# A change to a kernel

A Trainium2 kernel in raw Bass. Each change is traced through the code before it is run; then its result is given, and at the end why.

## The inputs

From the reference program:

~~~python
kernel_name = 'mk_gnn_resnorm_d4_gnn_r16_336a2b'
~~~

The reference program's inputs, by name, type and shape:

~~~text
x: float32 [6250, 64]
src: int32 [206250]
dst: int32 [206250]
edge_attr_64: float32 [206250, 64]
L0_gnn_W1: float32 [64, 64]
L0_gnn_b1: float32 [64]
L0_gnn_W2: float32 [64, 64]
L0_gnn_b2: float32 [64]
L1_gnn_We1: float32 [192, 128]
L1_gnn_be1: float32 [128]
L1_gnn_We2: float32 [128, 64]
L1_gnn_be2: float32 [64]
L1_gnn_Wn1: float32 [128, 128]
L1_gnn_bn1: float32 [128]
L1_gnn_Wn2: float32 [128, 64]
L1_gnn_bn2: float32 [64]
L2_gnn_W_key: float32 [64, 64]
L2_gnn_b_key: float32 [64]
L2_gnn_W_query: float32 [64, 64]
L2_gnn_b_query: float32 [64]
L2_gnn_W_value: float32 [64, 64]
L2_gnn_b_value: float32 [64]
L2_gnn_W_skip: float32 [64, 64]
L2_gnn_b_skip: float32 [64]
~~~

## The kernel

This version passes the check below. Parts that the changes do not touch are left out, as marked.

~~~python
import concourse.bass as bass
from concourse import mybir
from contextlib import ExitStack
N = 6250
E = 206250
D = 64
H = 128
P = 128
NB = -(-N // P)
NP = NB * P
FULL = N // NB
REST = N - FULL * NB
# ... lines 13 to 22 left out
PAIRS_N = (NB - 1) // 2
NS = NB - PAIRS_N
# ... lines 25 to 30 left out
NC = NB // CH
# ... lines 32 to 44 left out
SEQ = 2 * NC - 1
PLACES = PAIRS_N * SEQ + NC
EPS = 1e-5
DEG_EPS = 1e-8
def build(nc, x, src, dst, feat, W1, b1, W2, b2, We1, be1, We2, be2, Wn1, bn1, Wn2, bn2,
# ... lines 50 to 59 left out
    with ctx:
# ... lines 61 to 76 left out
        nat_rows = nc.dram_tensor("nat_rows", (PAIRS_N, WT * P), bf16, kind="Internal").ap()
# ... lines 78 to 155 left out
        dstn = sb("dstn", [P, PAIRS_N * WT], bf16)
# ... lines 157 to 173 left out
        before = carve(87, NB * WT, bf16)
# ... lines 175 to 183 left out
        natT = carve(19.5, PAIRS_N * P, bf16, WT)
# ... lines 185 to 394 left out
        def later(w, c, n):
            return not isinstance(w, int) or w * NC + c >= n
# ... lines 397 to 411 left out
        def blocks(eng, body, turns=2):
            if turns == 3:
                for u in range(7):
                    body(u, u % 3, u // 2, u % 2 == 0, first=u == 0)
                with eng.Fori(1, (NB - 1) // 6) as i:
# ... lines 417 to 422 left out
            with eng.Fori(2, NB // 2 + 1) as i:
                body(i * 2 - 1, 1)
                body(i * 2, 0)
        def place(j, q):
            if isinstance(j, int) and j == PAIRS_N:
                return "slots", q
            return ("natural" if q % 2 else "slots"), q // 2
        def earlier(j, odd, q, back):
            return (j, odd, q - back) if q >= back else (j - 1, 1 - odd, SEQ + q - back)
        def count_at(j, q):
            return j * SEQ + (q + 1)
# ... lines 434 to 437 left out
        def slot_position(j, c):
            return c if isinstance(j, int) and j == PAIRS_N else 2 * c
        def pairs(eng, body):
            body(0, 0, first=True)
            body(1, 1)
            with eng.Fori(1, PAIRS_N // 2) as i:
                body(i * 2, 0)
                body(i * 2 + 1, 1)
            body(PAIRS_N, 0)
        def free_again(eng, signal, j, kind, c):
            ring, n = (4, NC) if kind == "slots" else (3, NCH)
            if c >= ring:
                eng.wait_ge(signal, count_at(j, slot_position(j, c - ring) if kind == "slots" else 2 * (c - ring) + 1))
            elif not isinstance(j, int) or j > 0:
                last = c + ring if c + ring < n else c
                eng.wait_ge(signal, j * SEQ + ((2 * last if kind == "slots" else 2 * last + 1) + 1 - SEQ))
        @block.sync
        def _(sp):
# ... lines 456 to 498 left out
            sp.dma_start(nat_rows.rearrange("w (t p) -> t w p", t=WT), natT.rearrange("t (w p) -> t w p", w=PAIRS_N))\
# ... lines 500 to 539 left out
            def slots(k):
# ... lines 541 to 549 left out
                def load(j, kept, between=True):
                    n = j * 2 + (0 if kept else 1)
                    for c in range(NC):
                        if not isinstance(n, int) or n > 0:
# ... lines 554 to 566 left out
                def load_slots(j, c):
                    free_again(sp, pre_made, j, "slots", c)
                    if not isinstance(j, int) or j > 0 or c >= 4:
# ... lines 570 to 580 left out
                def load_natural(j, n, first):
                    free_again(sp, pre_made, j, "natural", n)
# ... lines 583 to 592 left out
                def load_pair(j, before=None):
                    first = sp.value_load(start_i[0:1, bass.ds(j + NS, 1)], min_val=0, max_val=E - WE)
                    for q in range(SEQ):
                        kind, c = place(j, q)
                        if kind == "slots":
# ... lines 598 to 602 left out
                if k == 4:
                    load_pair(0)
                    with sp.Fori(1, PAIRS_N) as j:
                        load_pair(j, j - 1)
                    for c in range(NC):
                        load_slots(PAIRS_N, c)
                    store_pair(PAIRS_N - 1)
                    sp.wait_ge(zb_kept, NS)
                    sp.dma_start(acc[k][PAIRS_N * P:NS * P, :], ystage[:, :]).then_inc(y_stored, 16)
                else:
                    load(0, True, False)
                    load(0, False, False)
                    with sp.Fori(1, PAIRS_N) as j:
                        load(j, True)
                        load(j, False)
                    load(PAIRS_N, True)
                    store(PAIRS_N - 1, False)
                    store(PAIRS_N, True)
                sp.wait_ge(y_stored, 16 * NB * (m + 1))
                sp.dma_start(AG[:, 0:NB * w_], nodes(acc[k][0:NP, :])).then_inc(agg_in, 16)
            def general(k):
# ... lines 624 to 632 left out
                if k == 4:
                    ftv = feat.rearrange("(p t) f -> p t f", p=EP)
                    with sp.Fori(0, ET) as t:
# ... lines 636 to 649 left out
            for k in range(4, 7):
# ... lines 651 to 658 left out
                if k in FAST:
                    with sp.If(fast):
                        (slots if k in SLOT_PASSES else product)(k)
# ... lines 662 to 673 left out
        def _(pool):
# ... lines 675 to 693 left out
            def general(k):
# ... lines 695 to 701 left out
                with pool.Fori(0, ET) as t:
# ... lines 703 to 719 left out
                def body(w, odd, j, kept, first=False):
                    for c in range(NC):
                        i = (c + odd) % 3
                        pool.wait_ge(msg_res, w * NC + (PLACES + c + 1))
                        pool.tensor_tensor(hid3[i][:, 2 * n:3 * n], hid3[i][:, n:2 * n], upper3[i][:, n:2 * n], ALU.subtract)\
                            .then_inc(msg_lo, 1)
# ... lines 726 to 759 left out
            def fetch(w, c):
                h = c % 2
                first = pool.value_load(start_i[0:1, bass.ds(w, 1)], min_val=0, max_val=E - WE)
                if not isinstance(w, int) or w > 0 or c >= 2:
# ... lines 764 to 768 left out
            def fetch_rows(w, odd):
                pool.wait_ge(srow_made, w + 1)
                if not isinstance(w, int) or w >= 2:
# ... lines 772 to 774 left out
            def put_features(w, odd, more=True):
                for c in range(FCH):
# ... lines 777 to 781 left out
                    for t in range(FT):
                        n = c * FT + t
                        i = n % LIVE
                        if not isinstance(w, int) or w > 0 or n >= LIVE:
# ... lines 786 to 802 left out
            with pool.Fori(1, NS // 2) as i:
# ... lines 804 to 808 left out
            def gather_sources():
# ... lines 810 to 812 left out
                def body(j, odd, first=False, more=True):
                    for n in range(NCH):
                        if n >= 3:
                            pool.wait_ge(q_added, j * NCH + (n - 2))
                        elif not first:
                            pool.wait_ge(q_added, j * NCH + (n + 1 - 3))
                        if n == 0:
                            pool.wait_ge(gidx_in, j * 16 + 16)
                        pool.nop(nofuse=True)
                        for t in range(TN):
                            tile = n * TN + t
                            if not first or n > 0:
                                pool.wait_ge(q_in[t], j * (NCH * 16) + n * 16)
                                pool.nop(nofuse=True)
                            pool.indirect_dma_start(qgot[n % 3][:, slot_of[t] * P:(slot_of[t] + 1) * P], None, tab_src[4],
                                                    bass.IndirectOffsetOnAxis(ap=gidx[odd][:, tile:tile + 1].bitcast(u32), axis=0))\
                                .then_inc(q_in[t], 16)
                        if n == 1 and more:
                            fetch_sources(j + 1, 1 - odd)
# ... lines 832 to 836 left out
                with pool.Fori(1, PAIRS_N // 2 - 1) as i:
                    body(i * 2, 0)
                    body(i * 2 + 1, 1)
                body(PAIRS_N - 2, 0)
                body(PAIRS_N - 1, 1, more=False)
# ... lines 842 to 851 left out
        def _(pe):
# ... lines 853 to 930 left out
            def edge_pass(k):
                w = W_TAB[k]
                with pe.Fori(0, ET) as t:
# ... lines 934 to 946 left out
            def place_edges():
# ... lines 948 to 991 left out
                def body(w, odd, last=None):
                    if last is None or last < NB:
                        count_before(w, odd)
                    if not isinstance(w, int) or w >= 3:
                        rows_of(w - 3)
                    if last is None or last < NB:
                        add_tiles_before(w, odd)
                    if not isinstance(w, int) or 1 <= w <= NB:
                        ranks_of(w - 1)
                    if not isinstance(w, int) or 2 <= w <= NB + 1:
                        fill_slots(w - 2, odd)
                pe.wait_ge(dstn_made, 1)
                for w in range(PAIRS_N):
# ... lines 1005 to 1010 left out
                with pe.Fori(0, (NB - 3) // 2) as i:
# ... lines 1012 to 1044 left out
                def body(w, odd, first=False):
                    for c in range(NC):
                        counts(w, c, first)
                        if c >= 2:
                            add_rows(w, c - 2, odd)
                        elif not first:
                            add_rows(w - 1, NC + c - 2, 1 - odd)
# ... lines 1052 to 1054 left out
            def turn_chunk(c):
                if not isinstance(c, int) or c > 0:
# ... lines 1057 to 1062 left out
            def hidden_chunk(c):
                if not isinstance(c, int) or c > 0:
# ... lines 1065 to 1070 left out
            def by_source(k):
# ... lines 1072 to 1101 left out
                with pe.Fori(1, NC) as o:
                    chunk(o)
            def by_target():
# ... lines 1105 to 1125 left out
                with pe.Fori(1, NC) as g:
# ... lines 1127 to 1135 left out
            def edge_pairs():
                pe.wait_ge(splits_lo, 2 * NC)
                def transpose_features(j, odd, q):
                    kind, c = place(j, q)
                    if kind == "slots":
# ... lines 1141 to 1145 left out
                    if not isinstance(j, int) or j + q > 0:
# ... lines 1147 to 1150 left out
                def meet(j, odd, q):
# ... lines 1152 to 1155 left out
                    if not isinstance(j, int) or j > 0 or q >= 2:
                        j2, _, q2 = earlier(j, odd, q, 2)
                        kind2, c2 = place(j2, q2)
                        if kind2 == "slots":
# ... lines 1160 to 1163 left out
                    for b in range(CH if kind == "slots" else TN):
                        cut = slice(b * P, (b + 1) * P)
                        to = at + place_of[b] * P
                        if kind == "slots":
# ... lines 1168 to 1172 left out
                        for s in range(3):
                            table = dsplit[:, bass.ds(j * (3 * H) + (s * H + (0 if kind == "slots" else NS * 3 * H)), H)]
                            nc.tensor.matmul(PS[:, to:to + P], (selp[c % 4] if kind == "slots" else seln[c % 3])[:, cut], table,
                                             start=kind == "natural" and s == 0 and b < 2, stop=False, skip_group_check=True)
                    for b in range(CH if kind == "slots" else TN):
                        to = at + place_of[b] * P
                        half, n = (half_of[b], pair_of[b]) if kind == "slots" else (b % 2, b // 2)
# ... lines 1180 to 1183 left out
                def add_up(j, odd, q):
                    kind, c = place(j, q)
                    if kind == "slots":
# ... lines 1187 to 1196 left out
                    end = (NC if kind == "slots" else NCH) - 1
# ... lines 1198 to 1201 left out
                def later_pair(j, n):
                    return not isinstance(j, int) or j >= n
                def body(j, odd, first=False):
                    for q in range(NC if isinstance(j, int) and j == PAIRS_N else SEQ):
                        transpose_features(j, odd, q)
                        for lag, part in ((2, meet), (4, add_up)):
                            if q >= lag or not first:
                                part(*earlier(j, odd, q, lag))
                pairs(pe, body)
                for q in range(NC - 2, NC):
                    meet(PAIRS_N, 0, q)
                    add_up(PAIRS_N, 0, q - 2)
                for q in range(NC - 2, NC):
                    add_up(PAIRS_N, 0, q)
            def slots(k):
# ... lines 1217 to 1257 left out
                def body(w, odd, j, kept, first=False):
                    for c in range(NC):
                        meet(w, c, odd, j, kept)
                        if c >= 2:
                            add_up(w, c - 2, odd)
                        elif not first:
                            add_up(w - 1, NC + c - 2, (odd - 1) % turns)
# ... lines 1265 to 1267 left out
            def fast_or_general(k):
                with pe.If(fast):
                    if k == 4:
                        edge_pairs()
                    else:
                        (slots if k in SLOT_PASSES else by_source)(k)
# ... lines 1274 to 1300 left out
        def _(act):
# ... lines 1302 to 1332 left out
            def gates():
                with act.Fori(0, ET) as t:
                    act.wait_ge(gate_in, t + 1)
                    nc.scalar.activation(msg[:, 0:D], msg[:, 0:D], ACT.Sigmoid).then_inc(gate_out, 1)
            def place_edges():
# ... lines 1338 to 1379 left out
                def body(w, odd, last=None):
                    if last is None or last < NB:
                        keep_totals(w, odd)
                        repeat_pay(w, odd)
                    if not isinstance(w, int) or w >= 3:
                        keep_rows(w - 3)
                    if last is None or last < NB:
                        keep_before(w)
                    if not isinstance(w, int) or 1 <= w <= NB:
                        keep_rank(w - 1, 1 - odd)
                    if not isinstance(w, int) or 2 <= w <= NB + 1:
                        keep_slots(w - 2)
                act.wait_ge(natT_made, 1)
                nc.scalar.activation(natT[:, :], PS[0:WT, 0:PAIRS_N * P], ACT.Copy).then_inc(natT_kept, 1)
                for w in range(3):
                    body(w, w % 2)
                with act.Fori(0, (NB - 3) // 2) as i:
# ... lines 1397 to 1400 left out
            def make_counts():
# ... lines 1402 to 1407 left out
                def body(w, odd, n, last=False):
                    reused = not isinstance(n, int) or n > 0
                    for c in range(NC):
                        if c == 2 and not last:
                            repeat_slots(w + 1, 1 - odd)
                        if c == 0 and reused:
                            act.wait_ge(cnt_stored[odd], n * 32)
                            act.wait_ge(y_made, w - 1)
                        act.wait_ge(ct_made, w * NC + (c + 1))
                        nc.scalar.activation(ctw[odd][:, c * CH * P:(c + 1) * CH * P], PS[:, unit_slot(2 * c)], ACT.Copy)\
                            .then_inc(ct_kept, 1)
                        if c in ON_A:
                            act.wait_ge(cs_made, w * NC + (c + 1))
                            nc.scalar.activation(csw[odd][:, c * CH * P:(c + 1) * CH * P], PS[:, unit_slot(2 * c + 1)], ACT.Copy)\
                                .then_inc(cs_kept, 1)
# ... lines 1423 to 1426 left out
                with act.Fori(1, NB // 2) as i:
# ... lines 1428 to 1430 left out
            def split_first(table, of, to, g):
                nc.scalar.activation(to[:, chunk_of(g), 0, :], of, ACT.Copy).then_inc(hi_made, 1)
            def split_second(table, of, to, g):
                act.wait_ge(res_made, table * NC + g + 1)
                nc.scalar.activation(to[:, chunk_of(g), 1, :], of, ACT.Copy).then_inc(mid_made, 1)
            def parts_of(tile, w):
                return tile[:, 0:NB * 3 * w].rearrange("p (b s f) -> p b s f", b=NB, s=3)
            def layer0():
                e1, y1, e2 = parts_of(esplit, D + 1), parts_of(psplit2, D), parts_of(esplit, D)
                for g in range(NC + 1):
                    if g < NC:
                        act.wait_ge(grp_made, g + 1)
                        split_first(0, ysum3[:, chunk_of(g), :], e1, g)
                    if g > 0:
                        split_second(0, ysum3[:, chunk_of(g - 1), :], e1, g - 1)
                F3 = Fc.rearrange("p (b f) -> p b f", b=CH)
                for c in range(NC):
                    act.wait_ge(xT_made, c + 1)
                    if c > 0:
                        act.wait_ge(lin_made, c)
                    nc.scalar.activation(XTc[0:D + 1, :], PS[0:D + 1, 2048:2048 + CH * P], ACT.Copy).then_inc(xT_copied, 1)
                    act.wait_ge(lin_kept, c + 1)
                    split_first(1, F3, y1, c)
                    split_second(1, F3, y1, c)
                for g in range(NC):
                    act.wait_ge(grp_made, NC + g + 1)
                    split_first(2, ysum3[:, chunk_of(g), 0:D], e2, g)
                    split_second(2, ysum3[:, chunk_of(g), 0:D], e2, g)
            def product():
                e6, t6 = parts_of(esplit, D), ptab.rearrange("p (b f) -> p b f", b=NB)
                act.wait_ge(ptab_in, 16)
                for g in range(NC + 1):
                    if g < NC:
                        split_first(3, t6[:, chunk_of(g), :], e6, g)
                    if g > 0:
                        split_second(3, t6[:, chunk_of(g - 1), :], e6, g - 1)
            def slots(k):
                m = SLOT_PASSES.index(k)
                w_ = W_TAB[k]
                turns = TURNS[k]
                hid_, upper_ = (hid, upper) if k == 4 else (hid3, upper3)
                act.wait_ge(lin_kept_q, UNITS["l1pq"] * (m + 1))
                for i, (tb, sp_, wd, rest) in enumerate(((NV.rearrange("p b f -> p (b f)"), qsplit, H, qrest), (dtab, dsplit, w_, dtab))):
                    if i == 1:
                        act.wait_ge(dtab_in, 16 * (m + 1))
                    t3 = tb[:, 0:NB * wd].rearrange("p (b f) -> p b f", b=NB)
                    r3 = rest[:, 0:NB * wd].rearrange("p (b f) -> p b f", b=NB)
                    s3 = sp_[:, 0:NB * 3 * wd].rearrange("p (b s f) -> p b s f", b=NB, s=3)
                    with act.Fori(0, NC) as c:
                        nc.scalar.activation(s3[:, bass.ds(c * CH, CH), 0, :], t3[:, bass.ds(c * CH, CH), :], ACT.Copy)\
                            .then_inc(splits_hi, 1)
                    with act.Fori(0, NC) as c:
                        act.wait_ge(splits_res, c + (1 + NC * (2 * m + i)))
                        nc.scalar.activation(s3[:, bass.ds(c * CH, CH), 1, :], r3[:, bass.ds(c * CH, CH), :], ACT.Copy)\
                            .then_inc(splits_mid, 1)
                if k == 4:
                    return edge_pairs()
                def messages(w, c, odd):
                    i = (c + odd) % turns
                    n = CH * w_
                    act.wait_ge(pre_made, w * NC + (PLACES + c + 1))
                    if later(w, c, turns):
                        act.wait_ge(agg_made, w * NC + (PLACES + c + 1 - turns))
                    pre3 = PS[:, i * 1024:i * 1024 + CH * P].rearrange("p (j f) -> p j f", j=CH)
                    nc.scalar.activation(hid_[i][:, 0:n].rearrange("p (j f) -> p j f", j=CH), pre3[:, :, 0:D], ACT.Sigmoid)\
                        .then_inc(gate_made, 1)
                def first_part(w):
                    if later(w, 0, 1):
                        act.wait_ge(zb_kept, w + NS)
                    act.wait_ge(agg_made, w * NC + (PLACES + 4))
                    nc.scalar.activation(y0[:, 0:3 * w_], PS[:, 3072:3072 + 3 * w_], ACT.Copy).then_inc(za_kept, 1)
                def body(w, odd, j, kept, first=False):
                    for c in range(NC):
                        messages(w, c, odd)
                    first_part(w)
                blocks(act, body, turns)
            def edge_pairs():
                def keep_features(j, odd, q):
                    n = (4 if place(j, q)[0] == "slots" else TN // 2) * P
                    act.wait_ge(fT_made, count_at(j, q))
# ... lines 1511 to 1521 stand in the diff
                            act.wait_ge(agg_made, count_at(j, q) - 2)
                        nc.scalar.activation(hid[i][:, 0:CH * H], PS[:, i * 1024:i * 1024 + CH * H], ACT.Relu).then_inc(pre_free, 1)
                    else:
                        act.wait_ge(q_added, naturals_at(j, c))
                        nc.scalar.activation(hid[i][:, 0:TN * H], hid[i][:, 0:TN * H], ACT.Relu).then_inc(relu_made, 1)
                def store_hots(j, odd, q):
                    kind, c = place(j, q)
                    if kind == "slots":
                        act.wait_ge(sel_made, count_at(j, q))
                        act.nop(nofuse=True)
                        act.dma_start(hots[bass.ds(j, 1), c, :, :].rearrange("a p n -> p (a n)"), hotp[c % 4]).then_inc(hots_put[c % 4], 16)
# ... lines 1533 to 1547 stand in the diff
                with act.If(fast):
                    if k in SLOT_PASSES:
                        slots(k)
                    else:
                        product()
                if k == 5:
                    with act.If(1 - fast):
                        gates()
            load_windows(act, dst, dstw)
            place_edges()
            make_counts()
            act.wait_ge(flag_ready, 1)
            fast = act.value_load(flag_i[0:1, 0:1], min_val=0, max_val=1)
            with act.If(fast):
                layer0()
            with act.If(1 - fast):
                linear("l0a")
            linear("l0b")
            norm(0)
            linear("l1pq", NV)
            fast_or_general(4)
            node_mlp()
            norm(1)
            linear("l2", NV)
            fast_or_general(5)
            norm(2)
            act.wait_ge(std_in, 4)
            nc.scalar.activation(st[:, TMP, :], st[:, SUM, :], ACT.Sqrt, bias=epsc[:, 1:2]).then_inc(std_out, 1)
            fast_or_general(6)
            norm(4)
        @block.vector
        def _(dve):
            done = [0]
            def step(ins):
                done[0] += 1
                ins.then_inc(dve_step, 1)
                dve.wait_ge(dve_step, done[0])
            V = nc.vector
            step(V.memset(st[:, :, :], 0.0))
            step(V.memset(gcol[:, :], 0))
            step(V.memset(XA[:, :, D:D + 1], 1.0))
            def per_node(row, w):
                return st[:, row, :].rearrange("p (b a) -> p b a", a=1).to_broadcast((P, NB, w))
            def units(name, f):
                wo = D if UNITS[name] == 7 else H
                for u in range(UNITS[name]):
                    bs_ = unit_blocks(name, u)
                    dve.wait_ge(lin_made, units_before[name] + u + 1)
                    at = (3072 + u % 2 * 512) if name == "l1h" else (2048 + u % 2 * 1024)
                    o = PS[:, at:at + len(bs_) * wo].rearrange("p (b f) -> p b f", f=wo)
                    f(slice(bs_[0], bs_[-1] + 1), o).then_inc(lin_kept, 1)
                dve.wait_ge(lin_kept, units_before[name] + UNITS[name])
            def copy_turned_sums():
                for i in range(STEPS):
                    dve.wait_ge(aT_made, i + 1)
                    at = (i + 1) % 2 * 1024
                    V.tensor_copy(AT[:, i * GROUP * P:(i + 1) * GROUP * P], PS[:, at:at + GROUP * P]).then_inc(aT_copied, 1)
            def fold_weights():
                dve.wait_ge(fold_made, 1)
                V.tensor_copy(we2T[:, :], PS[0:D, 0:H]).then_inc(fold_kept, 1)
                dve.wait_ge(fold_made, 2)
                V.tensor_copy(wfold[:, :], PS[:, 512:512 + H]).then_inc(fold_kept, 1)
                V.tensor_tensor(wn1x[:, :], wn1x[:, :], PS[0:D + 2, 1024:1024 + H], ALU.add).then_inc(fold_kept, 1)
            norms = [0]
            def root():
                norms[0] += 1
                dve.wait_ge(std_out, norms[0])
            def layer_norm(to=None):
                step(V.tensor_reduce(st[:, SUM, :], XR[:, :, :], AX.X, ALU.add))
                step(V.tensor_scalar(st[:, SUM, :], st[:, SUM, :], 1.0 / D, None, ALU.mult))
                step(V.tensor_tensor(XR[:, :, :], XR[:, :, :], per_node(SUM, D), ALU.subtract))
                step(V.tensor_tensor(NV[:, :, 0:D], XR[:, :, :], XR[:, :, :], ALU.mult))
                V.tensor_reduce(st[:, VAR, :], NV[:, :, 0:D], AX.X, ALU.add).then_inc(std_in, 1)
                root()
                step(V.reciprocal(st[:, TMP, :], st[:, TMP, :]))
                step(V.tensor_tensor(XR if to is None else to, XR[:, :, :], per_node(TMP, D), ALU.mult))
            def inverse(to, of, step, at=slice(0, NB)):
                step(V.tensor_scalar(st[:, TMP, at], st[:, of, at], 1.0, None, ALU.max))
                step(V.reciprocal(st[:, TMP, at], st[:, TMP, at]))
                step(V.tensor_scalar(st[:, to, at], st[:, of, at], 0.0, None, ALU.is_gt))
# ... lines 1628 to 1646 left out
            def edge_pass(k):
# ... lines 1648 to 1651 left out
                with dve.Fori(0, ET) as t:
# ... lines 1653 to 1779 left out
                def body(w):
                    if w < NB:
                        match_classes(w, w % 2)
                    if 1 <= w <= NB:
                        spread_classes(w - 1, (w - 1) % 2)
                        pick_before(w - 1, (w - 1) % 2)
                    if 2 <= w <= NB + 1:
                        match_slots(w - 2, w % 2)
                    if 1 <= w <= NB:
                        weigh(w - 1, (w - 1) % 2)
# ... lines 1790 to 1796 left out
            def make_counts():
# ... lines 1798 to 1808 left out
                def keep(w, c, odd, n):
                    if c not in ON_V:
                        return
                    if not isinstance(n, int) or n > 0:
# ... lines 1813 to 1821 left out
                def body(w, odd, n, first=False):
                    for c in range(NC):
                        one_hots(w, c, odd, first)
                        if c > 0:
                            keep(w, c - 1, odd, n)
                        if c == 3 and not first:
                            add_parts(w - 1, 1 - odd)
# ... lines 1829 to 1832 left out
                with dve.Fori(1, NB // 2) as i:
# ... lines 1834 to 1945 left out
            def slots(k):
# ... lines 1947 to 1950 left out
                for i, (tb, sp_, wd, rest) in enumerate(((NV.rearrange("p b f -> p (b f)"), qsplit, H, qrest), (dtab, dsplit, w_, dtab))):
# ... lines 1952 to 1954 left out
                    with dve.Fori(0, NC) as c:
# ... lines 1956 to 1958 left out
                    with dve.Fori(0, NC) as c:
# ... lines 1960 to 1964 left out
                def select_rows(w, c, j):
                    dve.wait_ge(slot_in[c], 16 * w + (32 * NS + 16))
                    V.tensor_scalar(sel_c[c], sel_c[c], pnum1[:, 0:1], None, ALU.is_equal)
                def select_sums(w, c, j):
                    dve.wait_ge(agg_made, w * NC + (PLACES + c + 1 - NC))
                    if c == 0:
                        dve.wait_ge(sel_made, j * NC + PLACES)
                        repeat_sums(j + NS).then_inc(sum4_made, 1)
                        dve.wait_ge(sum4_made, j + (NS + 1))
                    match_sums(sumT[c], c).then_inc(sel_made, 1)
# ... lines 1975 to 1996 left out
                def body(w, odd, j, kept, first=False):
                    for c in range(NC):
                        old = (w, c - 2, odd) if c >= 2 else None if first else (w - 1, NC + c - 2, (odd - 1) % turns)
                        if old:
                            gate(*old)
                        if not kept:
                            select_rows(w, c, j)
                        if old:
                            residual(*old)
                        if not kept:
                            select_sums(w, c, j)
                        if c == 4 and not first:
                            second_part(w - 1)
# ... lines 2010 to 2014 left out
                dve.wait_ge(agg_in, 16 * (m + 1))
            def repeat_sums(w):
                return V.tensor_copy(sum4.rearrange("p (c j a) -> p c j a", c=NC, a=4),
                                     SD[:, bass.ds(w * (2 * NB), 2 * NB)].rearrange("p (c k j a) -> p c k j a", c=NC, k=2, a=1)
                                     [:, :, 1, :, :].to_broadcast((P, NC, CH, 4)))
            def match_sums(to, c):
                return V.tensor_tensor(to.rearrange("p (b s a) -> p b s a", b=CH, a=4),
                                       sum4[:, c * CH * 4:(c + 1) * CH * 4].rearrange("p (b s a) -> p b s a", s=1, a=4)
                                       .to_broadcast((P, CH, P // 4, 4)),
                                       iota1[:, :].rearrange("p (b s a) -> p b s a", b=1, a=4).to_broadcast((P, CH, P // 4, 4)),
                                       ALU.is_equal)
            def edge_pairs():
                def select_rows(j, q):
                    kind, c = place(j, q)
                    if kind == "slots":
                        dve.wait_ge(slot_in[c], 32 * j + 32)
                        to = selp[c % 4]
                    else:
                        dve.wait_ge(nat_in[c % 3], 64 * j + (32 * (c // 3) + 32))
                        to = seln[c % 3]
                    V.tensor_scalar(to, to, pnum1[:, 0:1], None, ALU.is_equal)
                def select_sums(j, q):
                    kind, c = place(j, q)
                    free_again(dve, agg_made, j, kind, c)
                    if q == 0:
                        if not isinstance(j, int) or j > 0:
                            dve.wait_ge(sel_made, j * SEQ)
                        if not isinstance(j, int) or j < PAIRS_N:
                            V.tensor_copy(sum4n.rearrange("p (t a) -> p t a", a=4),
                                          dstn[:, bass.ds(j * WT, WT)].rearrange("p (t a) -> p t a", a=1).to_broadcast((P, WT, 4)))
                        repeat_sums(j).then_inc(sum4_made, 1)
                        dve.wait_ge(sum4_made, j + 1)
                    if kind == "slots":
                        match_sums(sump[c % 4], c).then_inc(sel_made, 1)
                    else:
                        V.tensor_tensor(sumn[c % 3].rearrange("p (b s a) -> p b s a", b=TN, a=4),
                                        sum4n[:, c * TN * 4:(c + 1) * TN * 4].rearrange("p (b s a) -> p b s a", s=1, a=4)
                                        .to_broadcast((P, TN, P // 4, 4)),
                                        iota1[:, :].rearrange("p (b s a) -> p b s a", b=1, a=4).to_broadcast((P, TN, P // 4, 4)),
                                        ALU.is_equal).then_inc(sel_made, 1)
                def add_sources(j, odd, q):
                    kind, c = place(j, q)
                    if kind == "slots":
                        return
                    i = (q + odd) % 2
                    dve.wait_ge(pre_made, count_at(j, q))
                    if not isinstance(j, int) or j > 0 or q >= 2:
                        dve.wait_ge(agg_made, count_at(j, q) - 2)
                    for t in range(TN):
                        dve.wait_ge(q_in[t], j * (NCH * 16) + (c + 1) * 16)
                    n = TN * H // 2
                    V.tensor_tensor(hid[i][:, 0:TN * H].rearrange("p (k n) -> p k n", k=2),
                                    PS[:, i * 1024:(i + 1) * 1024].rearrange("p (k n) -> p k n", k=2)[:, :, 0:n],
                                    qgot[c % 3].rearrange("p (k n) -> p k n", k=2), ALU.add).then_inc(q_added, 1)
                def residual(j, odd, q):
                    kind, c = place(j, q)
                    i = (q + odd) % 2
                    n = (CH if kind == "slots" else TN) * H
                    if kind == "slots":
                        dve.wait_ge(pre_free, slots_at(j, c))
                    else:
                        dve.wait_ge(relu_made, naturals_at(j, c))
                    V.tensor_tensor(hid[i][:, n:2 * n], hid[i][:, 0:n], upper[i][:, 0:n], ALU.subtract).then_inc(msg_res, 1)
                def last_part(j, odd, q):
                    i = (q + odd) % 2
                    n = (CH if place(j, q)[0] == "slots" else TN) * H
                    dve.wait_ge(msg_res, count_at(j, q))
                    V.tensor_tensor(hid[i][:, 2 * n:3 * n], hid[i][:, n:2 * n], upper[i][:, n:2 * n], ALU.subtract)\
                        .then_inc(msg_lo, 1)
                def keep_natural(j):
                    if not isinstance(j, int) or j > 0:
                        dve.wait_ge(y_stored, 32 * j)
                    dve.wait_ge(agg_made, count_at(j, SEQ - 2))
                    V.tensor_reduce(ystage_n, PS[:, 2560:2560 + 3 * H].rearrange("p (s f) -> p f s", s=3), AX.X, ALU.add)\
                        .then_inc(nat_kept, 1)
                def keep_slots(j, odd):
                    if not isinstance(j, int) or j > 0:
                        dve.wait_ge(y_stored, 32 * j)
                    dve.wait_ge(agg_made, count_at(j, (NC if isinstance(j, int) and j == PAIRS_N else SEQ) - 1))
                    bank = 3072 + odd * 512
# ... lines 2095 to 2101 stand in the diff
                            add_sources(*old)
# ... lines 2103 to 2119 stand in the diff
                keep_slots(PAIRS_N, 0)
                dve.wait_ge(agg_in, 16)
            def fast_or_general(k):
                with dve.If(fast):
                    if k in SLOT_PASSES:
                        slots(k)
                    else:
                        product()
                with dve.If(1 - fast):
                    edge_pass(k)
                    dve.wait_ge(agg_in_general, 16 * k + 16)
                    if k not in SLOT_PASSES:
                        gstep(V.tensor_copy(ysum3[:, :, 0:D], sums(D)))
            TB3 = TB.rearrange("p (b f) -> p b f", b=NB)
            def sums(w):
                return AG[:, 0:NB * w].rearrange("p (b f) -> p b f", b=NB)
            dve.wait_ge(pool_const, 10)
            count_blocks()
            dve.wait_ge(x_in, 48)
            dve.wait_ge(weights_in, WEIGHTS)
            step(V.tensor_copy(XR[:, :, :], SK[:, :, :]))
            fold_weights()
            split_nodes()
            place_edges()
            make_counts()
            dve.wait_ge(y_kept, NB)
            fast = dve.value_load(flag_i[0:1, 0:1], min_val=0, max_val=1)
            with dve.If(fast):
                layer0()
            with dve.If(1 - fast):
                layer0_general()
            units("l0b", lambda at, o: V.tensor_tensor(XR[:, at, :], XR[:, at, :], o, ALU.add))
            layer_norm()
            V.memset(st[:, SUM, :], 0.0).then_inc(lin_in, 1)
            units("l1pq", lambda at, o: V.tensor_copy(NW[:, at, :], o))
            dve.wait_ge(lin_kept_q, UNITS["l1pq"])
            V.memset(st[:, SUM, :], 0.0).then_inc(tab_ready, 1)
            fast_or_general(4)
            V.memset(st[:, VAR, :], 0.0).then_inc(lin_in, 1)
            copy_turned_sums()
            dve.wait_ge(xT_copied, turns_before["l2"])
            step(V.tensor_tensor(XR[:, :, :], XR[:, :, :], bn2b[:, :].rearrange("p (a f) -> p a f", a=1).to_broadcast((P, NB, D)),
                                 ALU.add))
            units("l1h", lambda at, o: V.tensor_tensor(XR[:, at, :], XR[:, at, :], o, ALU.add))
            layer_norm()
            V.memset(st[:, SUM, :], 0.0).then_inc(lin_in, 1)
            def keys_and_skips(at, o):
                V.tensor_copy(NW[:, at, 0:D], o[:, :, 0:D])
                return V.tensor_tensor(XR[:, at, :], XR[:, at, :], o[:, :, D:H], ALU.add)
            units("l2", keys_and_skips)
            dve.wait_ge(lin_kept_q, 2 * UNITS["l1pq"])
            V.memset(st[:, SUM, :], 0.0).then_inc(tab_ready, 1)
            fast_or_general(5)
            step(V.tensor_tensor(XR[:, :, :], XR[:, :, :], sums(D), ALU.add))
            layer_norm()
            step(V.tensor_scalar(st[:, DDEG, :], st[:, DDEG, :], 1.0, None, ALU.add))
            step(V.tensor_scalar(st[:, DINV, :], st[:, DDEG, :], DEG_EPS, None, ALU.add))
            step(V.reciprocal(st[:, DINV, :], st[:, DINV, :]))
            V.tensor_tensor(st[:, SUM, :], st[:, DDEG, :], st[:, DINV, :], ALU.mult).then_inc(std_in, 1)
            root()
            step(V.reciprocal(st[:, SCL, :], st[:, TMP, :]))
            step(V.tensor_tensor(SK[:, :, :], XR[:, :, :], per_node(SCL, D), ALU.mult))
            V.tensor_copy(NW[:, :, 0:D], SK[:, :, :]).then_inc(tab_ready, 1)
            step(V.tensor_tensor(st[:, SCL, :], st[:, SCL, :], st[:, DINV, :], ALU.mult))
            fast_or_general(6)
            step(V.tensor_tensor(SK[:, :, :], SK[:, :, :], ysum3[:, :, 0:D], ALU.add))
            step(V.tensor_tensor(SK[:, :, :], SK[:, :, :], per_node(SCL, D), ALU.mult))
            step(V.tensor_tensor(XR[:, :, :], XR[:, :, :], SK[:, :, :], ALU.add))
            layer_norm(SK[:, :, :])
            V.memset(st[:, SUM, :], 0.0).then_inc(out_ready, 1)
_INS = ['x', 'src', 'dst', 'edge_attr_64', 'L0_gnn_W1', 'L0_gnn_b1', 'L0_gnn_W2', 'L0_gnn_b2',
        'L1_gnn_We1', 'L1_gnn_be1', 'L1_gnn_We2', 'L1_gnn_be2', 'L1_gnn_Wn1', 'L1_gnn_bn1', 'L1_gnn_Wn2', 'L1_gnn_bn2',
        'L2_gnn_W_key', 'L2_gnn_b_key', 'L2_gnn_W_query', 'L2_gnn_b_query', 'L2_gnn_W_value', 'L2_gnn_b_value',
        'L2_gnn_W_skip', 'L2_gnn_b_skip']
_OUTS = [((N, D), 'float32')]
def kernel(**inputs):
    import numpy as _np
    import concourse.bacc as _bacc
    from concourse import mybir as _mybir
    from concourse.bass_utils import run_bass_kernel_spmd as _run
# ... lines 2200 to 2211 left out
~~~

## The check

Each version is built for the chip and then run in the instruction-level simulator with its race detector on. The run must end, and the outputs must be finite and agree with the reference within bounds. A version can fail by a data race, a semaphore race, a deadlock, NaN or inf, wrong values, a read of memory that it has not written, or a refusal by the build. The simulator fills memory that was never written with NaN and refuses most reads of bytes that still belong to an earlier tile.

## Change 1, to the kernel above

~~~diff
--- before.py
+++ after.py
@@ -1511,11 +1511,9 @@
                     if not isinstance(j, int) or j > 0 or q >= 2:
                         act.wait_ge(pre_made, count_at(j, q) - 2)
                     nc.scalar.activation(fT[(q + odd) % 2][:, 0:n], PS[:, 2048:2048 + n], ACT.Copy).then_inc(fT_kept, 1)
-                def messages(j, odd, q, only):
+                def messages(j, odd, q):
                     kind, c = place(j, q)
                     i = (q + odd) % 2
-                    if kind != only:
-                        return
                     if kind == "slots":
                         act.wait_ge(pre_made, count_at(j, q))
                         if not isinstance(j, int) or j > 0 or q >= 2:
@@ -1533,15 +1531,13 @@
                 def body(j, odd, first=False):
                     for q in range(NC if isinstance(j, int) and j == PAIRS_N else SEQ):
                         keep_features(j, odd, q)
-                        if q >= 3 or not first:
-                            messages(*earlier(j, odd, q, 3), "natural")
                         if q >= 2 or not first:
                             store_hots(*earlier(j, odd, q, 2))
-                            messages(*earlier(j, odd, q, 2), "slots")
+                            messages(*earlier(j, odd, q, 2))
                 pairs(act, body)
                 for q in range(NC - 2, NC):
                     store_hots(PAIRS_N, 0, q)
-                    messages(PAIRS_N, 0, q, "slots")
+                    messages(PAIRS_N, 0, q)
                 for i in range(4):
                     act.wait_ge(hots_put[i], NS * (16 if i == 3 else 32))
             def fast_or_general(k):
@@ -2095,7 +2091,9 @@
                     V.tensor_reduce(ystage[:, :], PS[:, bank:bank + 3 * H].rearrange("p (s f) -> p f s", s=3), AX.X, ALU.add)\
                         .then_inc(zb_kept, 1)
                 def body(j, odd, first=False):
-                    for q in range(NC if isinstance(j, int) and j == PAIRS_N else SEQ):
+                    tail = isinstance(j, int) and j == PAIRS_N
+                    for q in range(NC if tail else SEQ):
+                        after = (j + 1, 0) if not tail and q == SEQ - 1 else (j, q) if tail and q > 0 else None if tail else (j, q + 1)
                         old = None if first and q < 2 else earlier(j, odd, q, 2)
                         older = None if first and q < 3 else earlier(j, odd, q, 3)
                         if old:
@@ -2103,17 +2101,27 @@
                         if older and place(older[0], older[2])[0] == "natural":
                             residual(*older)
                             last_part(*older)
-                        select_rows(j, q)
+                        if after:
+                            select_rows(*after)
                         if old and place(old[0], old[2])[0] == "slots":
                             residual(*old)
-                        select_sums(j, q)
+                        if after:
+                            select_sums(*after)
                         if old and place(old[0], old[2])[0] == "slots":
                             last_part(*old)
                         if q == 3 and not first:
                             keep_natural(j - 1)
                         if q == 5 and not first:
                             keep_slots(j - 1, 1 - odd)
-                pairs(dve, body)
+                select_rows(0, 0)
+                select_sums(0, 0)
+                body(0, 0, first=True)
+                body(1, 1)
+                with dve.Fori(1, PAIRS_N // 2 - 1) as i:
+                    body(i * 2, 0)
+                    body(i * 2 + 1, 1)
+                for j in range(PAIRS_N - 2, PAIRS_N + 1):
+                    body(j, j % 2)
                 for q in range(NC - 2, NC):
                     residual(PAIRS_N, 0, q)
                     last_part(PAIRS_N, 0, q)
~~~

### Trace

1. The hunks, in order.
   - ACT `messages` loses its `only` filter.
   - ACT `body` now calls `messages` for both kinds at lag 2. Naturals were at lag 3. This touches `hid`, PS, `pre_free`, `relu_made`, `q_added`.
   - The ACT epilogue call drops its kind argument.
   - DVE `body` selects place `after`, one ahead of q. This touches `selp`, `seln`, `sump`, `sumn`, `sum4`, `sum4n`, `sel_made`, `sum4_made`.
   - `pairs(dve, body)` becomes a prologue select of (0,0), bodies 0 and 1, a loop, and bodies 22, 23, 24.

2. Constants. N=6250 gives NB=49, PAIRS_N=24, NS=25. The rings and chunking fit CH=7, NC=7, so SEQ=13, PLACES=24*13+7=319. A pair has slots c=0..6 at even q and naturals c=0..5 at odd q. Pair 24 has seven slots at q=0..6.

3. ACT, naturals at lag 2. Step q=3 of pair 0 now runs `messages(0,0,1)`, which waits `act.wait_ge(q_added, naturals_at(j, c))`. The increment comes from DVE `add_sources(*old)`, whose old at step 3 is also place 1, and which stands first in that step. Can DVE be stuck behind ACT before that? DVE step q-1 ends with the slot work for place q-3, which needs `pre_free` of q-3, given by ACT at step q-1. It may also need `relu_made` of q-4, given by ACT at step q-2. Both precede ACT step q. `add_sources` itself needs `pre_made` of q-2 and `agg_made` of q-4. PE issues both at its step q, after `transpose_features(q)`, whose results ACT keeps at the head of its step q. The chain runs downward and no cycle forms.

4. Does the earlier Relu overwrite or read something too soon? It works in place on `hid[i]`, after `q_added`. The add was preceded by `dve.wait_ge(agg_made, count_at(j, q) - 2)`, which frees the previous user of the same parity. `residual` of a natural still waits `relu_made` at lag 3. `pre_free` counts slots only and `relu_made` naturals only, and within each kind the order is unchanged. Closed. The last natural, (23,11), is now handled at step (24,0), so the epilogue for q=5,6 holds only slots.

5. Which places are selected by DVE? The prologue takes (0,0). Pair 0 takes (0,1)..(0,12) and then (1,0). The loop has i=1..10, so pairs 2..21, and its last trip selects (22,0). Pair 22 selects (23,0) and pair 23 selects (24,0). Tail q=0 gives None and q=1..6 select (24,1)..(24,6). That is 24*13+7=319 selections in the old order, so every `sel_made >= count_at(...)` keeps its meaning. Parities agree: 22→0, 23→1, 24→0. The peeled int 24 also makes `place` return slots and skips the `dstn` copy, as needed, since `dstn` has only 24 blocks.

6. `sum4` and `sum4n` are rewritten at step 12 of pair j for pair j+1. Are readers left? `dve.wait_ge(sel_made, j * SEQ)` becomes (j+1)*13, meaning all of pair j, whose place 12 was selected at step 11. The wait can be met and covers the readers. `repeat_sums(j).then_inc(sum4_made, 1)` and the wait for j+1 then cover the new data before use. The Vector page of the Trainium skill warns that same-engine read-after-write needs a semaphore; this wait supplies it for `sum4`. The `sum4n` copy has a whole DVE instruction and a wait behind it before the first natural match.

7. The suspicion of a deadlock in `free_again(dve, agg_made, ...)`, now one step earlier. Distance back from the selected place:
   - slots with c>=4: 8 places; naturals with c>=3: 6;
   - across pairs, c=0 → place 8, c=1 → 10, c=2 → 12 (5 back), c=3 → 6 (13 back);
   - naturals 0, 1, 2 → places 7, 9, 11 (7 back).

   So at step q the nearest need is q-4. `last_part` of q-4 ran at step q-1 if natural and q-2 if slots. PE adds q-4 at its step q, after `meet(q-2)`, whose selection was made at DVE step q-3. Example: step 3 selects (j,4), needing (j-1,12); its `last_part` was at step 1. Closed.

8. The tail has tighter distances: (24,2) needs (23,12), 3 back. Selected at step (24,2), it finds `last_part(23,12)` already done at (24,1). PE adds it at step (24,3), after `meet(24,1)`, selected earlier. (24,4) needs (24,0), whose `last_part` was at step 2. Selecting (24,2) a step earlier would have been stuck; the `tail` branch avoids that. (24,0) is selected at (23,12) and needs (23,8), done.

9. Buffer overwrite by the earlier select. `select_rows` works in place after `slot_in[c]` or `nat_in[c % 3]`, so the load must have landed. SP's `free_again(sp, pre_made, ...)` orders that load behind the PE reads. `sump` and `sumn` wait on `agg_made`. The ACT DMA out of `hotp` must be done before a reload; that wait lies in left-out lines of `load_slots`, and it is count-based and unaltered. The DMA page says the full increment of 16 is what marks completion; the printed `slot_in` and `nat_in` waits use whole multiples.

10. `keep_natural` at q=3 and `keep_slots` at q=5 now follow the selections of places 4 and 6. Does a producer of those need the keeps? PE adds natural (j,1) only at step 5, needing `nat_kept` from DVE step 3; `agg_made` needed by selection 6 is an earlier pair's place 6. SP is the open point: `load_pair` calls `store_pair(before)` at a place in left-out lines. If that stood before place 6's load and waited for `zb_kept`, `select_rows(j,6)` would hang. The place is not printed, and no printed line puts the store there.

11. `y_stored` waits at the keeps are `32 * j`, for stores of the pair before, and are unaltered. The last pair's seven loads precede its `store_pair`, so they are not held by the keeps.

12. Weighing. New operands are old instructions with shifted indices, within range. The riskiest access is the advance `select_sums` into a ring slot, closed by `free_again` on `agg_made` with at least four completed steps, and by the unshifted tail. The remaining danger is a hang between the early `select_rows` and the unseen store position. The forecast is a pass.

Verdict before the run: it passes the check (chance of passing: 77 in 100).

### Result

The version passed the check.

## Why change 1 passed

A near version deadlocked:

~~~text
DeadlockException: Deadlock detected!
simulate(): machine quiescent with 42 timeline(s) still parked — deadlock:
  core 0 I-13117: parked on SemWait { wait: SyncWait { sync_type: semaphore, id: 220, ant_name: Some("msg_lo"), wait_mode: sem_ge_imm, wait_value: Some(312), wait_reg: None }, receive_overhead_ns: 29 }
  core 0 I-1774: parked on SemWait { wait: SyncWait { sync_type: semaphore, id: 216, ant_name: Some("pre_made"), wait_mode: sem_ge_imm, wait_value: Some(315), wait_reg: None }, receive_overhead_ns: 0 }
[cut]
~~~

From that version to this one:

~~~diff
--- before.py
+++ after.py
@@ -2094,5 +2094,5 @@
                     tail = isinstance(j, int) and j == PAIRS_N
                     for q in range(NC if tail else SEQ):
-                        after = (j, q + 1) if q + 1 < (NC if tail else SEQ) else None if tail else (j + 1, 0)
+                        after = (j + 1, 0) if not tail and q == SEQ - 1 else (j, q) if tail and q > 0 else None if tail else (j, q + 1)
                         old = None if first and q < 2 else earlier(j, odd, q, 2)
                         older = None if first and q < 3 else earlier(j, odd, q, 3)
~~~

The tightest place is the last pair on the vector queue. Selecting place (24,2) takes the ring slot of (23,12): in `free_again`, c=2 gives last=6, so the wait is `agg_made` >= 24*13+(12+1-13)=312. That needs `last_part` of (23,12), which runs at step (24,1) as `old`, after `select_sums(*after)`.

The passing line gives `(j, q) if tail and q > 0`. Step (24,1) therefore selects (24,1), whose wait is 310, then does the last part of (23,12). Step (24,2) is the first that waits for 312. In full pairs the nearest need is five places back, so selecting one ahead is safe there.

The near version used `(j, q + 1)` in the tail too. At step (24,1) it waited for 312 before issuing the `last_part` that leads to 312. The message shows a wait for `msg_lo` 312, likely the tensor queue's `add_up` of (23,12); its waits are left out. The wait for `pre_made` 315, which is place (24,2), fits that place never being selected. The rule comes from the code: an in-order queue must issue the work a wait depends on before that wait.

On a chip. No chip run of this version is shown, and a pass in the simulator leaves that open.

The trace in hindsight. Step 8 decided it: it found (24,2) to be three places back and said that selecting it a step earlier "would have been stuck", which is what the near run shows. The lag-2 and lag-3 steps, the 319 selections and the full-pair distances recount correctly. CH=7 in step 2 was inferred, and the `hotp` wait in step 9 and `nat_kept` in step 10 rested on left-out lines. Step 10's open doubt, where `store_pair` stands among the loads, is settled as far as a hang in the simulator goes: none occurred.

To carry over. When a ring's selection is moved one place ahead on an in-order queue, recompute the reuse distance for the shortened last pair separately, and check that the work releasing the slot is issued before the new wait.
